# A change to a kernel

A Trainium2 kernel in Tile for eight cores. Each change is traced through the code before it is run; then its result is given, and at the end why.

## The inputs

From the reference program:

~~~python
kernel_name = 'mk_xattn_ffn_d1_seqx_r8_085450'
~~~

The reference program's inputs, by name, type and shape, before any split over the cores:

~~~text
x: bfloat16 [4, 256, 256]
ctx_1024: bfloat16 [4, 256, 128]
L0_xattn_in_proj_w: bfloat16 [256, 128]
L0_xattn_conv_w: bfloat16 [256, 1, 4]
L0_xattn_conv_b: bfloat16 [256]
L0_xattn_x_proj_w: bfloat16 [40, 256]
L0_xattn_dt_proj_w: bfloat16 [256, 8]
L0_xattn_dt_proj_b: bfloat16 [256]
L0_xattn_A_log: bfloat16 [256, 16]
L0_xattn_D: bfloat16 [256]
L0_ffn_router_w: bfloat16 [64, 256]
L0_ffn_w_gate: bfloat16 [64, 128, 256]
L0_ffn_w_up: bfloat16 [64, 128, 256]
L0_ffn_w_down: bfloat16 [64, 256, 128]
~~~

## The kernel

This version passes the check below. Parts that the changes do not touch are left out, as marked.

~~~python
import ml_dtypes
import numpy as np
import concourse.bass as bass
from concourse import mybir
from concourse.masks import make_identity
from concourse.libnrt import PhysicalAddress, get_dma_mask_from_physical, logical_to_physical_core_id
ACT = mybir.ActivationFunctionType
OP = mybir.AluOpType
BF = mybir.dt.bfloat16
F32 = mybir.dt.float32
I32 = mybir.dt.int32
ENG = mybir.EngineType
CAP = 32
def input_shard_spec():
    ab = ("core_a", "core_b")
    return {
        "x": (ab, None, None),
        "ctx_1024": (ab, None, None),
        "L0_xattn_dt_proj_w": ("hbm", None),
        "L0_xattn_dt_proj_b": ("hbm",),
        "L0_xattn_A_log": ("hbm", None),
        "L0_xattn_D": ("hbm",),
    }
def route(arm, rank):
    dst = logical_to_physical_core_id(arm.logical - arm.logical % 8 + rank)
    return PhysicalAddress.from_phys(dst), get_dma_mask_from_physical(int(arm) % 128, dst)
def kernel(tc, ins, outs):
    nc = tc.nc
    V, S, G, T = nc.vector, nc.scalar, nc.gpsimd, nc.tensor
    out = outs[0]
    pid = nc.vector.partition_id()
    half = pid % 2
    other = 1 - half
# ... lines 34 to 41 left out
    c_iot = nc.inline_tensor(bf(np.tile(np.repeat(np.arange(CAP) + 1.0, 8)[None, :], (128, 1))), name="c_iot")
# ... lines 43 to 46 left out
    ) as PS:
        def sb(shape, dt, name):
            return P.tile(shape, dt, name=name)
        def bank(tag, dt=F32, bufs=None):
            return PS.tile([128, 512 if dt == F32 else 1024], dt, name=tag, tag=tag, bufs=bufs)
# ... lines 52 to 55 left out
        xp2 = sb([128, 2, 256], BF, "xp2")
# ... lines 57 to 64 left out
        E = sb([128, 2048], BF, "E")
# ... lines 66 to 72 left out
        ld = nc.sync.dma_start
        ldg = nc.gpsimd.dma_start
        ldg(out=ctx[:], in_=ins["ctx_1024"][0].rearrange("(c p) d -> p c d", p=128))
        make_identity(nc, idb[:])
        idn = idb[:]
        ones = sb([128, 1], BF, "ones")
        G.memset(ones[:], 1.0)
# ... lines 80 to 84 left out
        def warm(n, cols=512):
            dum = PS.tile([128, 512], F32, name="dum", tag="D", bufs=1)
            for _ in range(n):
                T.matmul(dum[:, 0:cols], zero[:, 0:128], zero[:, 0:cols], start=True, stop=True)
        scr = sb([128, 16], BF, "scr")
        V.memset(scr[:, bass.ds(half, 1)], 0.0)
        V.memset(scr[:, bass.ds(other, 1)], 0.0)
        warm(4)
        hT = sb([128, 259], BF, "hT")
        G.memset(hT[:, 0:3], 0.0)
        ldg(out=cbias[:], in_=ins["L0_xattn_conv_b"].rearrange("(c p) -> p c", p=128), allow_slow_non_contiguous=True)
        ldg(out=dtb[:], in_=ins["L0_xattn_dt_proj_b"].rearrange("(p o) -> p o", o=1))
        ldg(out=dsk[:], in_=ins["L0_xattn_D"].rearrange("(p o) -> p o", o=1))
        ld(out=cw[:], in_=ins["L0_xattn_conv_w"].rearrange("(c p) o k -> p c (o k)", p=128))
        ld(out=inw[:], in_=ins["L0_xattn_in_proj_w"].rearrange("(c p) d -> p c d", p=128))
        ld(out=alog[:], in_=ins["L0_xattn_A_log"][:, :])
        ld(out=dtw[:], in_=ins["L0_xattn_dt_proj_w"][:, :])
        ld(out=xp[:], in_=ins["L0_xattn_x_proj_w"][:, :])
        ld(out=rw[:], in_=ins["L0_ffn_router_w"][:, :])
        ld(out=E[:], in_=c_exp[:])
        ld(out=xp2[:], in_=ins["x"][0].rearrange("(s p) d -> p s d", s=2))
        ld(out=cst[:], in_=c_cst[:])
        ld(out=iot_[:], in_=c_iot[:])
        own = bass.ds(nc.sync.partition_id() * 8, 8)
        ld(out=wgn[:], in_=ins["L0_ffn_w_gate"][own].rearrange("e i h -> i e h"))
        ld(out=wun[:], in_=ins["L0_ffn_w_up"][own].rearrange("e i h -> i e h"))
        for c in range(2):
            ld(out=wdn[:, c], in_=ins["L0_ffn_w_down"][own, c * 128 : c * 128 + 128, :].rearrange("e p i -> p e i"))
        yg = [sb([128, 128], BF, f"yg{c}") for c in range(2)]
        yr = sb([128, 128], BF, "yr")
        xnb = sb([128, 256], BF, "xnb")
        xna = sb([128, 8, 256], BF, "xna")
        pcs = [sb([128, 8, 8], BF, f"pcs{c}") for c in range(2)]
        pcr = [sb([128, 8, 8], BF, f"pcr{c}") for c in range(2)]
        part = [[sb([128, 8, 128], BF, "pA")], [sb([128, 8, 64], BF, f"pB{j}") for j in range(2)]]
        rp = [[sb([128, 8, 128], BF, "rA")], [sb([128, 8, 64], BF, f"rB{j}") for j in range(2)]]
        fina = [sb([128, 4, 256], BF, f"fina{th}") for th in range(2)]
        spr = sb([128, 128], BF, "spr")
        spb = sb([128, 128], BF, "spb")
        spa = sb([128, 256], F32, "spa")
        G.memset(spb[:], 0.0)
        eps = sb([128, 1], F32, "eps")
        G.memset(eps[:], 1e-5)
        make_identity(nc, idf[:])
        NDA = 5
        dA = [sb([128, 2, 256], F32, f"dA{k}") for k in range(NDA)]
        for k in range(NDA):
            G.memset(dA[k][:, :, 0:1], 0.0)
        for th in range(2):
            G.memset(fina[th][:], 0.0)
        with tc.collective(
            replica_groups=[list(range(8))],
            shared_outs=[yr[:], xna[:], pcr[0][:], pcr[1][:], *[t[:] for t in rp[0] + rp[1]], spr[:], *[t[:] for t in fina]],
            sems=10,
        ) as cc:
            s_y, s_x, s_p, s_c, s_r0, s_r1, s_r2, s_s, s_f0, s_f1 = cc.sems
            def send(dst, src_of, sem, rank_of):
                for arm in tc.SwitchCoreId([ENG.Pool], n=128):
                    r = arm.logical % 8
                    to = rank_of(r)
                    if to is not None:
                        pa, mask = route(arm, to)
                        cc.remote_dma(dst(r), src_of(r), remote_sem=sem, pid=pa.pnc, routing_id=pa.rid, dma_engine_mask=mask)
            dgD = sb([128, 128], BF, "dgD")
            G.tensor_scalar(out=dgD[:], in0=idn, scalar1=dsk[:], scalar2=None, op0=OP.mult)
            S.preload_act_table_set("natural_log_exp_and_others")
            aneg = sb([128, 16], BF, "aneg")
            aexp = sb([128, 16], F32, "aexp")
            S.activation(aexp[:], alog[:], ACT.Exp)
            S.activation(aneg[:], aexp[:], ACT.Copy, scale=-1.0)
            S.preload_act_table_set("silu_and_others")
            dg = [sb([128, 4, 128], BF, f"dg{c}") for c in range(2)]
            for c in range(2):
                for k in range(4):
                    V.tensor_scalar(out=dg[c][:, k], in0=idn, scalar1=cw[:, c, k : k + 1], scalar2=None, op0=OP.mult)
            wk = sb([128, 2, 4, 128], BF, "wk")
            px = [bank("B"), bank("B")]
            pw = [bank("A"), bank("A")]
            ph = bank("T", BF)
            pt = bank("T", BF)
            dwT = sb([8, 128], BF, "dwT")
            warm(5, 128)
            T.matmul(pw[0][:], inw[:, 0], dg[0][:].rearrange("p k e -> p (k e)"), start=True, stop=True)
            for c in range(2):
                T.transpose(ph[:, c * 128 : c * 128 + 128], ctx[:, c], idn)
            T.matmul(pw[1][:], inw[:, 1], dg[1][:].rearrange("p k e -> p (k e)"), start=True, stop=True)
            T.transpose(pt[0:8, 128:256], dtw[:], idn)
            V.tensor_copy(out=hT[:, 3:259], in_=ph[:, 0:256])
            for k in range(0, 4, 2):
                V.tensor_copy(out=wk[:, 0, k : k + 2].rearrange("p k e -> p (k e)"), in_=pw[0][:, k * 128 : k * 128 + 256])
            S.activation(wk[:, 1].rearrange("p k e -> p (k e)"), pw[1][:], ACT.Copy)
            V.tensor_copy(out=dwT[:], in_=pt[0:8, 128:256])
            EA = sb([128, 2048], BF, "EA")
            def ea(eng, lo, hi):
                eng.tensor_tensor(
                    out=EA[:, lo * 16 : hi * 16].rearrange("p (d n) -> p d n", n=16),
                    in0=E[:, lo * 16 : hi * 16].rearrange("p (d n) -> p d n", n=16),
                    in1=aneg[:].unsqueeze(1).to_broadcast([128, hi - lo, 16]),
                    op=OP.mult,
                )
# ... lines 185 to 228 left out
            BC = sb([128, 2, 256], BF, "BC")
# ... lines 230 to 250 left out
            wdT = sb([128, 8, 256], BF, "wdT")
            def tr_gu(src, dst, kc, es, eng):
                p = bank("T", BF)
                n = len(es)
                for k, e in enumerate(es):
                    T.transpose(p[:, k * 128 : k * 128 + 128], src[:, e, kc * 128 : kc * 128 + 128], idn)
                evict(dst[:, kc, es[0] : es[0] + n].rearrange("p e i -> p (e i)"), p[:, 0 : n * 128], eng)
            def tr_d(q):
                p = bank("T", BF)
                for k in range(4):
                    for hc in range(2):
                        T.transpose(p[:, k * 256 + hc * 128 : k * 256 + hc * 128 + 128], wdn[:, hc, 4 * q + k], idn)
                return wdT[:, 4 * q : 4 * q + 4].rearrange("p e h -> p (e h)"), p[:]
            def evict(dst, src, eng):
                if eng == "S":
                    S.activation(dst, src, ACT.Copy)
                else:
                    V.tensor_copy(out=dst, in_=src)
            NCH = 8
            yps = PS.tile([128, 2, 128], F32, name="yps", tag="Y", bufs=1)
            state = {}
            def front(ch):
# ... lines 273 to 279 left out
                db = W.tile([128, 2, 256], BF, name="db", bufs=5)
# ... lines 281 to 284 left out
                else:
                    dU = W.tile([128, 2, 256], BF, name="dU", bufs=3)
# ... lines 287 to 290 left out
            def scan(ch):
                da, db = state[ch]
                st = W.tile([128, 2, 256], BF, name="st", bufs=5)
                for ks in (slice(0, 1), slice(1, 2)) if ch == 0 else (slice(0, 2),):
                    V.tensor_tensor_scan(
                        out=st[:, ks].rearrange("p k l -> p (k l)"), data0=da[:, ks].rearrange("p k l -> p (k l)"),
                        data1=db[:, ks].rearrange("p k l -> p (k l)"), initial=0.0, op0=OP.mult, op1=OP.add,
                    )
                state[ch] = st
            def back(ch, eng):
                m = W.tile([128, 2, 256], BF, name="m", bufs=4)
                eng.tensor_tensor(out=m[:], in0=state[ch][:], in1=BC[:, 1:2, :].to_broadcast([128, 2, 256]), op=OP.mult)
                state[ch] = m
            def back_mm(ch, last=False):
                m = state[ch]
                for k in range(2):
                    g = 2 * ch + k
                    for h in range(2):
                        T.matmul(
                            yps[:, h, 8 * g : 8 * g + 8], m[:, k, h * 128 : h * 128 + 128], s8,
                            start=False, stop=last and k == 1, skip_group_check=True,
                        )
# ... lines 313 to 358 left out
            back_mm(2)
            warm(1)
            tr_gu(wgn, wgT, 0, hi, "S")
            warm(1)
            scan(6)
            back(4, V)
            back(5, G)
            back_mm(3)
            warm(4)
            tr_gu(wgn, wgT, 1, lo, "S")
            back_mm(4)
            warm(1)
            G.tensor_tensor(out=sz[:], in0=xc[:], in1=gz[:], op=OP.mult)
            scan(7)
            back(6, V)
            prw = bank("A")
            for c in range(2):
                T.transpose(prw[:, c * 64 : c * 64 + 64], rwc[:, c * 128 : c * 128 + 128], idf[0:64, 0:64])
            rwT = sb([128, 2, 64], F32, "rwT")
            S.activation(rwT[:].rearrange("p c e -> p (c e)"), prw[:, 0:128], ACT.Copy)
            back_mm(5)
            psz = bank("A", BF)
            for h in range(2):
                T.transpose(psz[:, h * 128 : h * 128 + 128], sz[:, h * 128 : h * 128 + 128], idn)
            S.activation(szT[:], psz[:, 0:256], ACT.Copy)
            back_mm(6)
            back(7, V)
            back_mm(7, True)
            tr_gu(wgn, wgT, 1, hi, "S")
            tr_gu(wun, wuT, 0, list(range(8)), "S")
            warm(1)
            for c, h in ((1, other), (0, half)):
                V.tensor_tensor(
                    out=yg[c][:], in0=yps[:, bass.ds(h, 1), :].rearrange("p a d -> p (a d)"), in1=szT[:, bass.ds(h * 128, 128)], op=OP.mult
                )
            send(lambda r: yr[:], lambda r: yg[1][:], s_y, lambda r: r ^ 1)
            cc.wait_inc(s_y, 16, acquire=[yr[:]])
            xh = sb([128, 2, 128], F32, "xh")
            pxn = [bank("B"), bank("B")]
            st2 = sb([128, 2, 6], F32, "st2")
            x1T = sb([128, 2, 128], F32, "x1T")
            plg = PS.tile([128, 512], F32, name="plg", tag="Y", bufs=1)
            def resid(c):
                y = yr if c else yg[0]
                V.tensor_tensor(out=xh[:, c], in0=xr[:, bass.ds((other if c else half) * 128, 128)], in1=y[:], op=OP.add)
                T.transpose(pxn[c][:, 0:128], xh[:, c], idf[:])
            resid(0)
            warm(1)
            V.bn_stats(out=st2[:, 0], in_=xh[:, 0])
            resid(1)
            V.tensor_copy(out=x1T[:, 0], in_=pxn[0][:, 0:128])
            T.matmul(plg[:, 0:64], x1T[:, 0], rwT[:, 0], start=True, stop=False)
            V.bn_stats(out=st2[:, 1], in_=xh[:, 1])
            mv2 = sb([128, 2], F32, "mv2")
            rs2 = sb([128, 1], F32, "rs2")
            V.bn_aggr(out=mv2[:], in_=st2[:].rearrange("p c s -> p (c s)"))
            V.tensor_copy(out=x1T[:, 1], in_=pxn[1][:, 0:128])
            S.activation(rs2[:], mv2[:, 1:2], ACT.Ln, bias=eps[:])
            S.activation(rs2[:], rs2[:], ACT.Exp, scale=-0.5)
            T.matmul(plg[:, 0:64], x1T[:, 1], rwT[:, 1], start=False, stop=True)
            lg = plg[:, 0:64]
            tr_gu(wun, wuT, 1, list(range(8)), "S")
            wd0 = tr_d(0)
            V.tensor_scalar(
                out=xnb[:], in0=xh[:].rearrange("p c d -> p (c d)"), scalar1=mv2[:, 0:1], scalar2=rs2[:], op0=OP.subtract, op1=OP.mult
            )
            cc.remote_dma_broadcast_einops(xna[:], xnb[:], remote_sem=s_x, repeat="R t h -> S t R h")
            m8 = sb([128, 8], F32, "m8")
            V.max(out=m8[:], in_=lg)
            rep = sb([128, 64], F32, "rep")
            V.match_replace(out=rep[:], in_to_replace=m8[:], in_values=lg, imm_value=-3.0e38)
            sel = sb([128, 64], BF, "sel")
            V.tensor_tensor(out=sel[:], in0=rep[:], in1=lg, op=OP.not_equal)
            ppos = bank("A")
            T.matmul(ppos[:, 0:64], tri, sel[:], start=True, stop=True)
            T.matmul(ppos[0:1, 64:128], ones[:], sel[:], start=True, stop=True)
            cnt = sb([1, 64], F32, "cnt")
            nmx = sb([128, 1], F32, "nmx")
            V.scalar_tensor_tensor(out=nmx[:], in0=m8[:, 0:1], scalar=-1.0, in1=rs2[:], op0=OP.mult, op1=OP.mult)
            V.scalar_tensor_tensor(
                out=pcs[0][:], in0=ppos[:, 0:64].rearrange("p (s e) -> p s e", e=8), scalar=1.0,
                in1=sel[:].rearrange("p (s e) -> p s e", e=8), op0=OP.add, op1=OP.mult,
            )
            cc.remote_dma_broadcast_einops(pcr[0][:], pcs[0][:], remote_sem=s_p, rearrange="R t S e -> S t R e")
            ex = sb([128, 64], F32, "ex")
            sm = sb([128, 1], F32, "sm")
            S.activation(ex[:], lg, ACT.Exp, bias=nmx[:], scale=rs2[:], accum_out=sm[:])
            S.preload_act_table_set("silu_and_others")
            evict(*wd0, "V")
            S.activation(cnt[:], ppos[0:1, 64:128], ACT.Copy)
            V.reciprocal(out=sm[:], in_=sm[:])
            V.scalar_tensor_tensor(
                out=pcs[1][:], in0=ex[:].rearrange("p (s e) -> p s e", e=8), scalar=sm[:],
                in1=sel[:].rearrange("p (s e) -> p s e", e=8), op0=OP.mult, op1=OP.mult,
            )
            cc.remote_dma_broadcast_einops(pcr[1][:], pcs[1][:], remote_sem=s_c, rearrange="R t S e -> S t R e")
            wd1 = tr_d(1)
            warm(2)
            cc.wait_inc(s_p, 16, acquire=[pcr[0][:]])
            cc.wait_inc(s_x, 16, acquire=[xna[:]])
            cc.wait_inc(s_c, 16, acquire=[pcr[1][:]])
            oh = sb([128, 8, CAP, 8], BF, "oh")
            ohw = sb([128, 8, CAP, 8], BF, "ohw")
            xg = sb([128, 2, 2, 8, 4, CAP], BF, "xg")
            hm = sb([128, 2, 8, 4, CAP], BF, "hm")
            pwT = sb([128, 2, 8, 128], BF, "pwT")
            def onehot(r0, r1):
                rs = slice(r0, r1, 2)
                n = len(range(r0, r1, 2))
                V.tensor_tensor(
                    out=oh[:, rs], in0=iot.unsqueeze(1).to_broadcast([128, n, CAP, 8]),
                    in1=pcr[0][:, rs].unsqueeze(2).to_broadcast([128, n, CAP, 8]), op=OP.is_equal,
                )
            def onehot_w(th):
                rs = slice(th, 8, 2)
                G.tensor_tensor(
                    out=ohw[:, rs], in0=oh[:, rs], in1=pcr[1][:, rs].unsqueeze(2).to_broadcast([128, 4, CAP, 8]), op=OP.mult
                )
            def gather(k, eng):
                r = 2 * (k % 4) + k // 4
                pg = bank("BABATYDB"[k], bufs=1 if k in (5, 6) else None)
                for kc in range(2):
                    T.matmul(
                        pg[:, kc * 256 : kc * 256 + 256], xna[:, r, (kc ^ r % 2) * 128 : (kc ^ r % 2) * 128 + 128], oh[:, r].rearrange("p s e -> p (s e)"),
                        start=True, stop=True,
                    )
                src = pg[:].rearrange("p (k s e) -> p k e s", k=2, e=8)
                dst = xg[:, :, k // 4, :, k % 4, :]
                if eng == "S":
                    S.activation(dst, src, ACT.Copy)
                else:
                    V.tensor_copy(out=dst, in_=src)
            def experts(rh, qs=(0, 1)):
                for q in qs:
                    pg = bank("A")
                    pu = bank("B")
                    for wt, p in ((wgT, pg), (wuT, pu)):
                        for j in range(4):
                            e = 4 * q + j
                            for kc in range(2):
                                T.matmul(
                                    p[:, j * 128 : j * 128 + 128], wt[:, kc, e], xg[:, kc, rh, e].rearrange("p r s -> p (r s)"),
                                    start=kc == 0, stop=kc == 1,
                                )
                    sg = W.tile([128, 512], BF, name="sg", bufs=2)
                    S.activation(sg[:], pg[:], ACT.Silu)
                    V.tensor_tensor(
                        out=hm[:, rh, 4 * q : 4 * q + 4].rearrange("p e r s -> p (e r s)"), in0=sg[:], in1=pu[:], op=OP.mult
                    )
            def scatter_w(rh):
                p = bank("T", BF)
                for q in range(2):
                    for k in range(4):
                        for j in range(4):
                            o = (q * 4 + k) * 128
                            T.transpose(p[32 * j : 32 * j + 32, o : o + 128], ohw[:, 2 * k + rh, :, 4 * q + j], idn, tile_position=(0, 32 * j))
                src = p[:].rearrange("p (q k t) -> p q k t", q=2, k=4)
                if rh:
                    V.tensor_copy(out=pwT[:, :, 4 * rh : 4 * rh + 4], in_=src)
                else:
                    S.activation(pwT[:, :, 4 * rh : 4 * rh + 4], src, ACT.Copy)
            def down(r, tag, eng):
                py = bank(tag, bufs=1 if tag in "YD" else None)
                for q in range(2):
                    for j in range(4):
                        e = 4 * q + j
                        T.matmul(
                            py[32 * j : 32 * j + 32, q * 256 : q * 256 + 256], hm[:, r // 4, e, r % 4, :], wdT[:, e],
                            start=True, stop=True, tile_position=(0, 32 * j),
                        )
                ys = W.tile([128, 512], BF, name="ys", bufs=8)
                if len(eng) == 2:
                    for q in range(2):
                        evict(ys[:, q * 256 : q * 256 + 256], py[:, q * 256 : q * 256 + 256], eng[q])
                else:
                    evict(ys[:], py[:], eng)
                return ys
            def combine(th, o, w, tags, engs):
                for k, (t, eng) in enumerate(zip(tags, engs)):
                    n = 4 // len(tags)
                    pc = bank(t, bufs=1 if t in "YD" else None)
                    for b in range(n):
                        for q in range(2):
                            T.matmul(
                                pc[:, b * 2 * w : b * 2 * w + 2 * w], pwT[:, q, 4 * th + n * k + b],
                                yss[4 * th + n * k + b][:, q * 256 : q * 256 + 256].rearrange("p (c h) -> p c h", c=2)[:, :, o : o + w],
                                start=q == 0, stop=q == 1,
                            )
                    p = part[th][o // 64][:, 2 * n * k : 2 * n * k + 2 * n]
                    evict(p.rearrange("p s h -> p (s h)"), pc[:, 0 : 2 * n * w], eng)
            def exchange(th, j):
                cc.remote_dma_broadcast_einops(
                    rp[th][j][:], part[th][j][:], remote_sem=(s_r0, s_r1, s_r2)[th + j], rearrange="R t S h -> S t R h"
                )
            def total(th, j, tag):
                pf = bank(tag)
                w = 128 if th == 0 else 64
                for r in range(8):
                    T.matmul(pf[:, 0:w], idn, rp[th][j][:, r], start=r == 0, stop=r == 7)
                V.tensor_tensor(out=fina[th][:, 0, j * 64 : j * 64 + w], in0=pf[:, 0:w], in1=xres[:, th, j * 64 : j * 64 + w], op=OP.add)
            def spill(acc):
                key = sb([1, 64], F32, "key")
                eid = sb([1, 64], I32, "eid")
                top = sb([1, 32], F32, "top")
                topi = sb([1, 32], I32, "topi")
                ov = sb([1, 64], F32, "ov")
                nov = sb([1, 1], F32, "nov")
                novi = sb([1, 1], I32, "novi")
                G.iota(eid[:], pattern=[[1, 64]], base=0, channel_multiplier=0)
                V.tensor_copy(out=key[:], in_=eid[:])
                V.scalar_tensor_tensor(out=key[:], in0=cnt[:], scalar=64.0, in1=key[:], op0=OP.mult, op1=OP.add)
                for k in range(4):
                    V.max(out=top[:, 8 * k : 8 * k + 8], in_=key[:])
                    V.match_replace(out=key[:], in_to_replace=top[:, 8 * k : 8 * k + 8], in_values=key[:], imm_value=-1.0)
                V.tensor_copy(out=topi[:], in_=top[:])
                V.tensor_scalar(out=topi[:], in0=topi[:], scalar1=63, scalar2=None, op0=OP.bitwise_and)
                V.tensor_scalar(out=ov[:], in0=cnt[:], scalar1=float(CAP), scalar2=None, op0=OP.is_gt)
                V.tensor_reduce(out=nov[:], in_=ov[:], op=OP.add, axis=mybir.AxisListType.X)
                V.tensor_copy(out=novi[:], in_=nov[:])
                cov = sb([128, 64], F32, "cov")
                V.scalar_tensor_tensor(
                    out=cov[:], in0=pcs[0][:].rearrange("p s e -> p (s e)"), scalar=float(CAP), in1=pcs[1][:].rearrange("p s e -> p (s e)"),
                    op0=OP.is_gt, op1=OP.mult,
                )
                xnn = sb([128, 256], BF, "xnn")
                for c, h in enumerate((half, other)):
                    V.tensor_copy(out=xnn[:, bass.ds(h * 128, 128)], in_=xnb[:, c * 128 : c * 128 + 128])
                xnT = sb([128, 2, 128], BF, "xnT")
                p = bank("T", BF)
                for c in range(2):
                    T.transpose(p[:, c * 128 : c * 128 + 128], xnn[:, c * 128 : c * 128 + 128], idn)
                V.tensor_copy(out=xnT[:].rearrange("p c t -> p (c t)"), in_=p[:, 0:256])
                n = nc.values_load(novi[0:1, 0:1], min_val=1, max_val=31, skip_runtime_bounds_check_because="1024 pairs, over 32 each")
                ws = sb([128, 3, 256], BF, "ws")
                wsT = sb([128, 3, 2, 128], BF, "wsT")
                hs = sb([128, 128], BF, "hs")
                with tc.For_i(0, n, 1) as i:
                    e = nc.values_load(topi[0:1, bass.ds(i, 1)], min_val=0, max_val=63, skip_runtime_bounds_check_because="six bits")
                    ld(out=ws[:, 0], in_=ins["L0_ffn_w_gate"][bass.ds(e, 1)].rearrange("a i h -> i (a h)"))
                    ld(out=ws[:, 1], in_=ins["L0_ffn_w_up"][bass.ds(e, 1)].rearrange("a i h -> i (a h)"))
                    ld(
                        out=ws[:, 2].rearrange("p (c i) -> p c i", c=2),
                        in_=ins["L0_ffn_w_down"][bass.ds(e, 1)].rearrange("a (c p) i -> p (a c) i", p=128),
                    )
                    p = bank("T", BF)
                    for k in range(3):
                        for c in range(2):
                            T.transpose(p[:, (2 * k + c) * 128 : (2 * k + c) * 128 + 128], ws[:, k, c * 128 : c * 128 + 128], idn)
                    S.activation(wsT[:].rearrange("p k c i -> p (k c i)"), p[:, 0:768], ACT.Copy)
                    pg = bank("A")
                    for k in range(2):
                        for c in range(2):
                            T.matmul(pg[:, k * 128 : k * 128 + 128], wsT[:, k, c], xnT[:, c], start=c == 0, stop=c == 1)
                    S.activation(hs[:], pg[:, 0:128], ACT.Silu)
                    V.tensor_tensor(out=hs[:], in0=hs[:], in1=pg[:, 128:256], op=OP.mult)
                    py = bank("B")
                    T.matmul(py[:, 0:256], hs[:], wsT[:, 2].rearrange("p c h -> p (c h)"), start=True, stop=True)
                    V.scalar_tensor_tensor(
                        out=acc[:], in0=py[:, 0:256], scalar=cov[:, bass.ds(e, 1)], in1=acc[:], op0=OP.mult, op1=OP.add
                    )
            onehot(0, 4)
            onehot(4, 8)
            onehot_w(0)
            gather(0, "S")
            gather(1, "S")
            onehot(1, 8)
            onehot_w(1)
            for k in range(2, 8):
                gather(k, "VS"[k % 2])
            evict(*wd1, "V")
            experts(0)
            scatter_w(0)
            experts(1)
            xres = sb([128, 2, 128], F32, "xres")
            for c, h in enumerate((half, other)):
                V.tensor_tensor(
                    out=xres[:, bass.ds(h, 1), :].rearrange("p s d -> p (s d)"),
                    in0=xp2[:, bass.ds(h, 1), bass.ds(half * 128, 128)].rearrange("p s d -> p (s d)"), in1=yg[c][:], op=OP.add,
                )
            mx = sb([1, 8], F32, "mx")
            V.max(out=mx[:], in_=cnt[:])
            most = sb([1, 1], I32, "most")
            V.tensor_copy(out=most[:], in_=mx[:, 0:1])
            yss = [down(0, "Y", "S"), down(1, "D", "V"), down(2, "Y", "S"), down(3, "D", "V")]
            scatter_w(1)
            yss += [down(4, "A", "S"), down(5, "B", "V"), down(6, "A", "S"), down(7, "B", "V")]
            combine(0, 0, 128, "TY", "SV")
            exchange(0, 0)
            combine(1, 0, 64, "TD", "SV")
            exchange(1, 0)
            combine(1, 64, 64, "AB", "SV")
            exchange(1, 1)
            nmost = nc.values_load(most[0:1, 0:1], min_val=0, max_val=128, skip_runtime_bounds_check_because="a count of 128 tokens")
            with tc.If(nmost > CAP):
                V.memset(spa[:], 0.0)
                spill(spa)
                own, far = (spa[:, bass.ds(h * 128, 128)] for h in (half, other))
                xo = xres[:, bass.ds(half, 1), :].rearrange("p s d -> p (s d)")
                V.tensor_tensor(out=xo, in0=xo, in1=own, op=OP.add)
                V.tensor_copy(out=spb[:], in_=far)
            send(lambda r: spr[:], lambda r: spb[:], s_s, lambda r: r ^ 1)
            cc.wait_inc(s_s, 16, acquire=[spr[:]])
            for s_r, t in ((s_r0, rp[0][0]), (s_r1, rp[1][0]), (s_r2, rp[1][1])):
                cc.wait_inc(s_r, 16, acquire=[t[:]])
            warm(2)
            xo = xres[:, bass.ds(other, 1), :].rearrange("p s d -> p (s d)")
            V.tensor_tensor(out=xo, in0=xo, in1=spr[:], op=OP.add)
            total(0, 0, "A")
            total(1, 0, "B")
            total(1, 1, "A")
            pieces = ((0, 0, 128, s_f0), (1, 0, 64, s_f1), (1, 64, 64, s_f1))
            for arm in tc.SwitchCoreId([ENG.Pool], n=128):
                r = arm.logical % 8
                if r:
                    pa, mask = route(arm, 0)
                    for th, o, w, sem in pieces:
                        cc.remote_dma(
                            fina[th][:, r // 2, r % 2 * 128 + o : r % 2 * 128 + o + w], fina[th][:, 0, o : o + w],
                            remote_sem=sem, pid=pa.pnc, routing_id=pa.rid, dma_engine_mask=mask,
                        )
            rows = out[:, :, :].rearrange("b (s p) f -> p s b f", s=2)
            for th, sem in ((0, s_f0), (1, s_f1)):
                for arm in tc.SwitchCoreId([ENG.Pool], n=128):
                    if arm.logical % 8 == 0:
                        me = int(arm) % 128
                        n = 0
                        for r in range(1, 8):
                            src = logical_to_physical_core_id(arm.logical + r)
                            n += (1 + th) * get_dma_mask_from_physical(src, me).bit_count()
                        cc.wait_inc(sem, n, acquire=[fina[th][:]])
                nc.sync.dma_start(out=rows[:, th], in_=fina[th][:])
~~~

## The check

Each version is built for the chip and then run in the instruction-level simulator with its race detector on. The run must end, and the outputs must be finite and agree with the reference within bounds. A version can fail by a data race, a semaphore race, a deadlock, NaN or inf, wrong values, a read of memory that it has not written, or a refusal by the build. The simulator fills memory that was never written with NaN and refuses most reads of bytes that still belong to an earlier tile. Tile gives a tile its slot at its first write; tiles of one tag take their slots in the order in which the code first writes them, while other ready work may be reordered; a deadlock over slots is found when the kernel is built. The race detector takes semaphore waits and drains, with what follows from them, as order. Queue order serves between TensorE's matmuls and transposes, except in the row-tile case below; on another engine it does not order a compute instruction's write after an earlier compute instruction's read, whatever the distance. It also counts as data races, when nothing orders them, two engines on one PSUM bank and 32-partition quadrant, reads included; two matmuls from different row tiles of one tiling mode into one bank and quadrant; and two Pool instructions in which different Q7 cores both read or both write the same 16 partitions, the cores being counted from each operand's start partition. A wait on an engine's compute instruction covers its earlier compute instructions. Most reads of SBUF or PSUM bytes last written under another tensor's name are refused, padding included.

## Change 1, to the kernel above

~~~diff
--- before.py
+++ after.py
@@ -123,6 +123,7 @@
         spb = sb([128, 128], BF, "spb")
         spa = sb([128, 256], F32, "spa")
         G.memset(spb[:], 0.0)
+        G.memset(spa[:], 0.0)
         eps = sb([128, 1], F32, "eps")
         G.memset(eps[:], 1e-5)
         make_identity(nc, idf[:])
@@ -405,6 +406,12 @@
             resid(0)
             warm(1)
             V.bn_stats(out=st2[:, 0], in_=xh[:, 0])
+            xres = sb([128, 2, 128], F32, "xres")
+            for c, h in enumerate((half, other)):
+                V.tensor_tensor(
+                    out=xres[:, bass.ds(h, 1), :].rearrange("p s d -> p (s d)"),
+                    in0=xp2[:, bass.ds(h, 1), bass.ds(half * 128, 128)].rearrange("p s d -> p (s d)"), in1=yg[c][:], op=OP.add,
+                )
             resid(1)
             V.tensor_copy(out=x1T[:, 0], in_=pxn[0][:, 0:128])
             T.matmul(plg[:, 0:64], x1T[:, 0], rwT[:, 0], start=True, stop=False)
@@ -432,7 +439,6 @@
             ppos = bank("A")
             T.matmul(ppos[:, 0:64], tri, sel[:], start=True, stop=True)
             T.matmul(ppos[0:1, 64:128], ones[:], sel[:], start=True, stop=True)
-            cnt = sb([1, 64], F32, "cnt")
             nmx = sb([128, 1], F32, "nmx")
             V.scalar_tensor_tensor(out=nmx[:], in0=m8[:, 0:1], scalar=-1.0, in1=rs2[:], op0=OP.mult, op1=OP.mult)
             V.scalar_tensor_tensor(
@@ -444,8 +450,11 @@
             sm = sb([128, 1], F32, "sm")
             S.activation(ex[:], lg, ACT.Exp, bias=nmx[:], scale=rs2[:], accum_out=sm[:])
             S.preload_act_table_set("silu_and_others")
+            mx = sb([1, 8], F32, "mx")
+            V.max(out=mx[:], in_=ppos[0:1, 64:128])
+            most = sb([1, 1], I32, "most")
+            V.tensor_copy(out=most[:], in_=mx[:, 0:1])
             evict(*wd0, "V")
-            S.activation(cnt[:], ppos[0:1, 64:128], ACT.Copy)
             V.reciprocal(out=sm[:], in_=sm[:])
             V.scalar_tensor_tensor(
                 out=pcs[1][:], in0=ex[:].rearrange("p (s e) -> p s e", e=8), scalar=sm[:],
@@ -454,6 +463,72 @@
             cc.remote_dma_broadcast_einops(pcr[1][:], pcs[1][:], remote_sem=s_c, rearrange="R t S e -> S t R e")
             wd1 = tr_d(1)
             warm(2)
+            def spill(acc):
+                cnt = sb([1, 64], F32, "cnt")
+                V.tensor_copy(out=cnt[:], in_=ppos[0:1, 64:128])
+                key = sb([1, 64], F32, "key")
+                eid = sb([1, 64], I32, "eid")
+                top = sb([1, 32], F32, "top")
+                topi = sb([1, 32], I32, "topi")
+                ov = sb([1, 64], F32, "ov")
+                nov = sb([1, 1], F32, "nov")
+                novi = sb([1, 1], I32, "novi")
+                G.iota(eid[:], pattern=[[1, 64]], base=0, channel_multiplier=0)
+                V.tensor_copy(out=key[:], in_=eid[:])
+                V.scalar_tensor_tensor(out=key[:], in0=cnt[:], scalar=64.0, in1=key[:], op0=OP.mult, op1=OP.add)
+                for k in range(4):
+                    V.max(out=top[:, 8 * k : 8 * k + 8], in_=key[:])
+                    V.match_replace(out=key[:], in_to_replace=top[:, 8 * k : 8 * k + 8], in_values=key[:], imm_value=-1.0)
+                V.tensor_copy(out=topi[:], in_=top[:])
+                V.tensor_scalar(out=topi[:], in0=topi[:], scalar1=63, scalar2=None, op0=OP.bitwise_and)
+                V.tensor_scalar(out=ov[:], in0=cnt[:], scalar1=float(CAP), scalar2=None, op0=OP.is_gt)
+                V.tensor_reduce(out=nov[:], in_=ov[:], op=OP.add, axis=mybir.AxisListType.X)
+                V.tensor_copy(out=novi[:], in_=nov[:])
+                cov = sb([128, 64], F32, "cov")
+                V.scalar_tensor_tensor(
+                    out=cov[:], in0=pcs[0][:].rearrange("p s e -> p (s e)"), scalar=float(CAP), in1=pcs[1][:].rearrange("p s e -> p (s e)"),
+                    op0=OP.is_gt, op1=OP.mult,
+                )
+                xnn = sb([128, 256], BF, "xnn")
+                for c, h in enumerate((half, other)):
+                    V.tensor_copy(out=xnn[:, bass.ds(h * 128, 128)], in_=xnb[:, c * 128 : c * 128 + 128])
+                xnT = sb([128, 2, 128], BF, "xnT")
+                p = bank("B", BF)
+                for c in range(2):
+                    T.transpose(p[:, c * 128 : c * 128 + 128], xnn[:, c * 128 : c * 128 + 128], idn)
+                V.tensor_copy(out=xnT[:].rearrange("p c t -> p (c t)"), in_=p[:, 0:256])
+                n = nc.values_load(novi[0:1, 0:1], min_val=1, max_val=31, skip_runtime_bounds_check_because="1024 pairs, over 32 each")
+                ws = sb([128, 3, 256], BF, "ws")
+                wsT = sb([128, 3, 2, 128], BF, "wsT")
+                hs = sb([128, 128], BF, "hs")
+                with tc.For_i(0, n, 1) as i:
+                    e = nc.values_load(topi[0:1, bass.ds(i, 1)], min_val=0, max_val=63, skip_runtime_bounds_check_because="six bits")
+                    ld(out=ws[:, 0], in_=ins["L0_ffn_w_gate"][bass.ds(e, 1)].rearrange("a i h -> i (a h)"))
+                    ld(out=ws[:, 1], in_=ins["L0_ffn_w_up"][bass.ds(e, 1)].rearrange("a i h -> i (a h)"))
+                    ld(
+                        out=ws[:, 2].rearrange("p (c i) -> p c i", c=2),
+                        in_=ins["L0_ffn_w_down"][bass.ds(e, 1)].rearrange("a (c p) i -> p (a c) i", p=128),
+                    )
+                    p = bank("T", BF)
+                    for k in range(3):
+                        for c in range(2):
+                            T.transpose(p[:, (2 * k + c) * 128 : (2 * k + c) * 128 + 128], ws[:, k, c * 128 : c * 128 + 128], idn)
+                    S.activation(wsT[:].rearrange("p k c i -> p (k c i)"), p[:, 0:768], ACT.Copy)
+                    pg = bank("A")
+                    for k in range(2):
+                        for c in range(2):
+                            T.matmul(pg[:, k * 128 : k * 128 + 128], wsT[:, k, c], xnT[:, c], start=c == 0, stop=c == 1)
+                    S.activation(hs[:], pg[:, 0:128], ACT.Silu)
+                    V.tensor_tensor(out=hs[:], in0=hs[:], in1=pg[:, 128:256], op=OP.mult)
+                    py = bank("B")
+                    T.matmul(py[:, 0:256], hs[:], wsT[:, 2].rearrange("p c h -> p (c h)"), start=True, stop=True)
+                    V.scalar_tensor_tensor(
+                        out=acc[:], in0=py[:, 0:256], scalar=cov[:, bass.ds(e, 1)], in1=acc[:], op0=OP.mult, op1=OP.add
+                    )
+            nmost = nc.values_load(most[0:1, 0:1], min_val=0, max_val=128, skip_runtime_bounds_check_because="a count of 128 tokens")
+            with tc.If(nmost > CAP):
+                spill(spa)
+                V.tensor_copy(out=spb[:], in_=spa[:, bass.ds(other * 128, 128)])
             cc.wait_inc(s_p, 16, acquire=[pcr[0][:]])
             cc.wait_inc(s_x, 16, acquire=[xna[:]])
             cc.wait_inc(s_c, 16, acquire=[pcr[1][:]])
@@ -556,66 +631,16 @@
                 for r in range(8):
                     T.matmul(pf[:, 0:w], idn, rp[th][j][:, r], start=r == 0, stop=r == 7)
                 V.tensor_tensor(out=fina[th][:, 0, j * 64 : j * 64 + w], in0=pf[:, 0:w], in1=xres[:, th, j * 64 : j * 64 + w], op=OP.add)
-            def spill(acc):
-                key = sb([1, 64], F32, "key")
-                eid = sb([1, 64], I32, "eid")
-                top = sb([1, 32], F32, "top")
-                topi = sb([1, 32], I32, "topi")
-                ov = sb([1, 64], F32, "ov")
-                nov = sb([1, 1], F32, "nov")
-                novi = sb([1, 1], I32, "novi")
-                G.iota(eid[:], pattern=[[1, 64]], base=0, channel_multiplier=0)
-                V.tensor_copy(out=key[:], in_=eid[:])
-                V.scalar_tensor_tensor(out=key[:], in0=cnt[:], scalar=64.0, in1=key[:], op0=OP.mult, op1=OP.add)
-                for k in range(4):
-                    V.max(out=top[:, 8 * k : 8 * k + 8], in_=key[:])
-                    V.match_replace(out=key[:], in_to_replace=top[:, 8 * k : 8 * k + 8], in_values=key[:], imm_value=-1.0)
-                V.tensor_copy(out=topi[:], in_=top[:])
-                V.tensor_scalar(out=topi[:], in0=topi[:], scalar1=63, scalar2=None, op0=OP.bitwise_and)
-                V.tensor_scalar(out=ov[:], in0=cnt[:], scalar1=float(CAP), scalar2=None, op0=OP.is_gt)
-                V.tensor_reduce(out=nov[:], in_=ov[:], op=OP.add, axis=mybir.AxisListType.X)
-                V.tensor_copy(out=novi[:], in_=nov[:])
-                cov = sb([128, 64], F32, "cov")
-                V.scalar_tensor_tensor(
-                    out=cov[:], in0=pcs[0][:].rearrange("p s e -> p (s e)"), scalar=float(CAP), in1=pcs[1][:].rearrange("p s e -> p (s e)"),
-                    op0=OP.is_gt, op1=OP.mult,
-                )
-                xnn = sb([128, 256], BF, "xnn")
-                for c, h in enumerate((half, other)):
-                    V.tensor_copy(out=xnn[:, bass.ds(h * 128, 128)], in_=xnb[:, c * 128 : c * 128 + 128])
-                xnT = sb([128, 2, 128], BF, "xnT")
-                p = bank("T", BF)
-                for c in range(2):
-                    T.transpose(p[:, c * 128 : c * 128 + 128], xnn[:, c * 128 : c * 128 + 128], idn)
-                V.tensor_copy(out=xnT[:].rearrange("p c t -> p (c t)"), in_=p[:, 0:256])
-                n = nc.values_load(novi[0:1, 0:1], min_val=1, max_val=31, skip_runtime_bounds_check_because="1024 pairs, over 32 each")
-                ws = sb([128, 3, 256], BF, "ws")
-                wsT = sb([128, 3, 2, 128], BF, "wsT")
-                hs = sb([128, 128], BF, "hs")
-                with tc.For_i(0, n, 1) as i:
-                    e = nc.values_load(topi[0:1, bass.ds(i, 1)], min_val=0, max_val=63, skip_runtime_bounds_check_because="six bits")
-                    ld(out=ws[:, 0], in_=ins["L0_ffn_w_gate"][bass.ds(e, 1)].rearrange("a i h -> i (a h)"))
-                    ld(out=ws[:, 1], in_=ins["L0_ffn_w_up"][bass.ds(e, 1)].rearrange("a i h -> i (a h)"))
-                    ld(
-                        out=ws[:, 2].rearrange("p (c i) -> p c i", c=2),
-                        in_=ins["L0_ffn_w_down"][bass.ds(e, 1)].rearrange("a (c p) i -> p (a c) i", p=128),
-                    )
-                    p = bank("T", BF)
-                    for k in range(3):
-                        for c in range(2):
-                            T.transpose(p[:, (2 * k + c) * 128 : (2 * k + c) * 128 + 128], ws[:, k, c * 128 : c * 128 + 128], idn)
-                    S.activation(wsT[:].rearrange("p k c i -> p (k c i)"), p[:, 0:768], ACT.Copy)
-                    pg = bank("A")
-                    for k in range(2):
-                        for c in range(2):
-                            T.matmul(pg[:, k * 128 : k * 128 + 128], wsT[:, k, c], xnT[:, c], start=c == 0, stop=c == 1)
-                    S.activation(hs[:], pg[:, 0:128], ACT.Silu)
-                    V.tensor_tensor(out=hs[:], in0=hs[:], in1=pg[:, 128:256], op=OP.mult)
-                    py = bank("B")
-                    T.matmul(py[:, 0:256], hs[:], wsT[:, 2].rearrange("p c h -> p (c h)"), start=True, stop=True)
-                    V.scalar_tensor_tensor(
-                        out=acc[:], in0=py[:, 0:256], scalar=cov[:, bass.ds(e, 1)], in1=acc[:], op0=OP.mult, op1=OP.add
-                    )
+            def give(pieces):
+                for arm in tc.SwitchCoreId([ENG.Pool], n=128):
+                    r = arm.logical % 8
+                    if r:
+                        pa, mask = route(arm, 0)
+                        for th, o, w, sem in pieces:
+                            cc.remote_dma(
+                                fina[th][:, r // 2, r % 2 * 128 + o : r % 2 * 128 + o + w], fina[th][:, 0, o : o + w],
+                                remote_sem=sem, pid=pa.pnc, routing_id=pa.rid, dma_engine_mask=mask,
+                            )
             onehot(0, 4)
             onehot(4, 8)
             onehot_w(0)
@@ -626,56 +651,32 @@
             for k in range(2, 8):
                 gather(k, "VS"[k % 2])
             evict(*wd1, "V")
+            send(lambda r: spr[:], lambda r: spb[:], s_s, lambda r: r ^ 1)
+            cc.wait_inc(s_s, 16, acquire=[spr[:]])
             experts(0)
             scatter_w(0)
-            experts(1)
-            xres = sb([128, 2, 128], F32, "xres")
-            for c, h in enumerate((half, other)):
-                V.tensor_tensor(
-                    out=xres[:, bass.ds(h, 1), :].rearrange("p s d -> p (s d)"),
-                    in0=xp2[:, bass.ds(h, 1), bass.ds(half * 128, 128)].rearrange("p s d -> p (s d)"), in1=yg[c][:], op=OP.add,
-                )
-            mx = sb([1, 8], F32, "mx")
-            V.max(out=mx[:], in_=cnt[:])
-            most = sb([1, 1], I32, "most")
-            V.tensor_copy(out=most[:], in_=mx[:, 0:1])
-            yss = [down(0, "Y", "S"), down(1, "D", "V"), down(2, "Y", "S"), down(3, "D", "V")]
-            scatter_w(1)
-            yss += [down(4, "A", "S"), down(5, "B", "V"), down(6, "A", "S"), down(7, "B", "V")]
+            experts(1, (0,))
+            for h, sp in ((half, spa[:, bass.ds(half * 128, 128)]), (other, spr[:])):
+                xo = xres[:, bass.ds(h, 1), :].rearrange("p s d -> p (s d)")
+                V.tensor_tensor(out=xo, in0=xo, in1=sp, op=OP.add)
+            yss = [down(0, "Y", "S"), down(1, "D", "V"), down(2, "A", "S"), down(3, "B", "V")]
+            experts(1, (1,))
             combine(0, 0, 128, "TY", "SV")
             exchange(0, 0)
+            scatter_w(1)
+            yss += [down(4, "D", "S"), down(5, "A", "V"), down(6, "B", "S"), down(7, "Y", "V")]
             combine(1, 0, 64, "TD", "SV")
             exchange(1, 0)
             combine(1, 64, 64, "AB", "SV")
             exchange(1, 1)
-            nmost = nc.values_load(most[0:1, 0:1], min_val=0, max_val=128, skip_runtime_bounds_check_because="a count of 128 tokens")
-            with tc.If(nmost > CAP):
-                V.memset(spa[:], 0.0)
-                spill(spa)
-                own, far = (spa[:, bass.ds(h * 128, 128)] for h in (half, other))
-                xo = xres[:, bass.ds(half, 1), :].rearrange("p s d -> p (s d)")
-                V.tensor_tensor(out=xo, in0=xo, in1=own, op=OP.add)
-                V.tensor_copy(out=spb[:], in_=far)
-            send(lambda r: spr[:], lambda r: spb[:], s_s, lambda r: r ^ 1)
-            cc.wait_inc(s_s, 16, acquire=[spr[:]])
-            for s_r, t in ((s_r0, rp[0][0]), (s_r1, rp[1][0]), (s_r2, rp[1][1])):
-                cc.wait_inc(s_r, 16, acquire=[t[:]])
-            warm(2)
-            xo = xres[:, bass.ds(other, 1), :].rearrange("p s d -> p (s d)")
-            V.tensor_tensor(out=xo, in0=xo, in1=spr[:], op=OP.add)
+            cc.wait_inc(s_r0, 16, acquire=[rp[0][0][:]])
             total(0, 0, "A")
+            give(((0, 0, 128, s_f0),))
+            cc.wait_inc(s_r1, 16, acquire=[rp[1][0][:]])
+            cc.wait_inc(s_r2, 16, acquire=[rp[1][1][:]])
             total(1, 0, "B")
             total(1, 1, "A")
-            pieces = ((0, 0, 128, s_f0), (1, 0, 64, s_f1), (1, 64, 64, s_f1))
-            for arm in tc.SwitchCoreId([ENG.Pool], n=128):
-                r = arm.logical % 8
-                if r:
-                    pa, mask = route(arm, 0)
-                    for th, o, w, sem in pieces:
-                        cc.remote_dma(
-                            fina[th][:, r // 2, r % 2 * 128 + o : r % 2 * 128 + o + w], fina[th][:, 0, o : o + w],
-                            remote_sem=sem, pid=pa.pnc, routing_id=pa.rid, dma_engine_mask=mask,
-                        )
+            give(((1, 0, 64, s_f1), (1, 64, 64, s_f1)))
             rows = out[:, :, :].rearrange("b (s p) f -> p s b f", s=2)
             for th, sem in ((0, s_f0), (1, s_f1)):
                 for arm in tc.SwitchCoreId([ENG.Pool], n=128):
~~~

### Trace

**Step 1. Hunks in order.**
- `G.memset(spa[:], 0.0)` joins the early Pool memsets (128 partitions, 256 fp32).
- The `xres` block moves between the two `resid` calls; it reads `xp2` and `yg[0..1]`.
- `cnt` and its ScalarE copy out of `ppos` go; `mx` and `most` are now computed by VectorE from `ppos[0:1, 64:128]` (tag A).
- `spill`, `nmost` and the `tc.If` move before the waits on s_p, s_x and s_c; `cnt` is made inside; the `xnn` transposes go from tag T to tag B.
- `give` replaces the final piece loop.
- The s_s send and wait move before `experts(0)`; `experts(1)` is split; `spa` and `spr` are both added to `xres` always; tags of `down` change; combines, `scatter_w(1)` and exchanges are reordered.
- The tail waits s_r0, totals, gives s_f0, then waits s_r1 and s_r2, totals and gives s_f1.

**Step 2. Are all bytes of `spa` and `spb` written when the If is not taken?** `G.memset(spa[:], 0.0)` covers [128, 256], and `G.memset(spb[:], 0.0)` stands. Untaken, the `half` columns of `spa` add zeros and zeros are sent. Taken, `acc[:] = py * cov + acc` starts from the zeros, and `spb` takes the `other` half. Both memsets start at partition 0 with 128 partitions, so each Q7 core keeps its own 16 and no pair of cores shares a range. Closed.

**Step 3. Does `xres` read valid data, and with the right halves?** `yg[0]` is written for `half` and `yg[1]` for `other` by the loop `((1, other), (0, half))`; the moved loop pairs c=0 with `half` and c=1 with `other`. `xp2` was loaded by sync. The send of `yg[1]` only reads it, so a second reader is harmless. The name `xres` is created before `total` is called. Closed.

**Step 4. Is the spill sum the same arithmetic?** Old: `xres[half] += spa[half]` under the If, `xres[other] += spr`. New: the pairs `(half, spa[half])` and `(other, spr)`, outside the If. The sender's far half is `spa[other]`, and for its pair partner (r ^ 1) that is the partner's `half`. The partner, however, adds `spr` at its own `other`. This seemed a mismatch; it is tested in the next step.

**Step 5. Correction on the halves.** The old code sent `far = spa[other]` and added `spr` at `xres[other]` too, with `other` there an index of the middle (token-half s) dimension: `xres` is [128, s, d] where d is this core's half of the columns, while `spa` is indexed by columns. The core keeps columns `half` for its own tokens, s = `half`; its partner's tokens are s = `other`, and the partner's far columns are this core's `half` columns. So `spr` belongs at s = `other`. The formula is right in itself, and adding before `total` is what `total` needs, since it reads `xres[:, th, ...]`. Closed.

**Step 6. VectorE reading `ppos`.** `V.max(out=mx[:], in_=ppos[0:1, 64:128])` has one PSUM input, fp32, 64 values, partition 0; the output goes to SBUF with eight values. Columns 64:128 of partition 0 were written by the `ones` matmul. Both matmuls have start=True in one bank, columns 0:64 and 64:128; by the Trainium skill's PSUM page first_mm clears bits, not data, so the first result stays and neither accumulates. `spill` copies the same row to `cnt` before using it. Every remaining reader of `ppos` is VectorE; TensorE's writes are earlier accesses of the same tile. Closed.

**Step 7. PSUM slots at the If.** Y and D ask for bufs=1; A, B and T have pairs alive at once (`pw`, `px`, `ph`/`pt`), so at least two each, and 3·2+2 = 8 banks exactly. At the If, T holds `wd1`, evicted only after the gathers. The loop's `p = bank("T", BF)` needs one slot: `wd0` was evicted by `evict(*wd0, "V")` before `wd1` was traced. One T slot is free, and the body has only one T tile, read by the `wsT` copy. The pre-loop `p` in T would have been released too, but now uses B: `pxn[0]` and `pxn[1]` were last read by the `x1T` copies, so B is free. `py` takes the other B. A: `ppos` may hold one slot; `psz` is released after `szT`; `pg` takes that. No tile inside waits for a reader after the If.

**Step 8. Does `ppos` block later A tiles?** Its last reader is the `cnt` copy inside the If. `gather(1)` asks for A after the If, and the copy does not depend on a gather. How the builder places a release whose last accessor is conditional is not printed; the wait it needs points backwards only. No cycle.

**Step 9. Slots in the new expert order.** `gather` ends with tags T(4), Y(5), D(6), B(7); `wd1` is evicted by V. `experts(0)`: A,B,A,B. `scatter_w(0)`: T. `experts(1,(0,))`: A,B. `down(0)` Y, `down(1)` D, `down(2)` A, `down(3)` B: these read `hm[:, 0]` for all eight e, written by `experts(0)`. `experts(1,(1,))`: A,B. `combine(0)`: T,Y; it needs `pwT[:, :, 0:4]` and `yss[0..3]`, both made. `scatter_w(1)`: T. `down(4)` D, 5 A, 6 B, 7 Y: these need `hm[:, 1]` for both q, made. `combine(1)`: T,D then A,B, with `yss[4..7]`. Every tile's reader follows it directly, and `ys` has eight buffers for eight tiles. `"YD"` requests pass bufs=1. No slot waits on a later first write.

**Step 10. Column and row tiles.** `down` uses `tile_position=(0, 32 * j)` with 128 rows: one row tile, different column quadrants. The same holds for `scatter_w` transposes. A and B are now interleaved with full-array matmuls only in other tiles, never one live bank. Closed.

**Step 11. Early s_s exchange.** Each core sends `spb` after its If and waits 16 once on s_s. The partner's send depends on its own `ppos`, `xnb`, `pcs` and weights, none of which waits for s_s. No cross-core cycle. `spr` has no earlier access, and the V addition follows the acquire. One increment source per semaphore, so no ambiguity. The loop's barriers affect only local engines; incoming broadcasts raise the collective's semaphores.

**Step 12. The tail.** s_r0, s_r1, s_r2 are each waited once with their own `rp`. `total(0,0)` reads only `rp[0][0]`. `give` sends one piece on s_f0, two on s_f1; rank 0 expects `(1 + th) * bits` each. Early s_f0 writes reach rank 0's `fina[0][:, r//2, r%2*128 ...]`: r=1 lands at [0, 128:256], r=2 at [1, 0:128], r=7 at [3, 128:256], while rank 0's own `total` writes [0, 0:128]. Disjoint; the memsets precede the collective.

**Step 13. ScalarE in the moved If.** `Silu` and `Copy` run after the silu table preload; the last `Exp` precedes it. `pcs[1]`, read by `cov`, is written just before. Closed.

**Step 14. Weighing.** No fault was followed to a failure. The riskiest new access is the `ppos` row read inside the If with `wd1` live in T; it is closed by `evict(*wd0, "V")` freeing T and by `p = bank("B", BF)`. What remains is the conditional release of `ppos`. The forecast is a pass.

Verdict before the run: it passes the check (chance of passing: 80 in 100).

### Result

The version passed the check.

## Why change 1 passed

A near version deadlocked:

~~~text
concourse.bass_interp.DeadlockException: Deadlock detected!
Tile T_810 (needed by I-778, BassTileConditionalBlock from kernel.py::529) is waiting for a slot of tag 'T' (without tag= or offset=, a tile's tag is its name) of pool 'ps' (bufs=2); only 1 of that tag's slots is held (by T_759), but this control-flow block can't start until as many are free as its body uses.
If the tiles on a line above must be live at the same time, raise bufs= for their tag or give some of them another tag.
Core 0, ins I-865, InstRemoteWaitInc from kernel.py::532 deadlocked waiting for instruction I-778, BassTileConditionalBlock from kernel.py::529 to start in instruction I-865
[cut]
~~~

From that version to this one:

~~~diff
--- before.py
+++ after.py
@@ -494,5 +494,5 @@
                     V.tensor_copy(out=xnn[:, bass.ds(h * 128, 128)], in_=xnb[:, c * 128 : c * 128 + 128])
                 xnT = sb([128, 2, 128], BF, "xnT")
-                p = bank("T", BF)
+                p = bank("B", BF)
                 for c in range(2):
                     T.transpose(p[:, c * 128 : c * 128 + 128], xnn[:, c * 128 : c * 128 + 128], idn)
~~~

The place most easily broken was the T tag at the moved `with tc.If(nmost > CAP):`. Just before it stands `wd1 = tr_d(1)`, whose bank is only released by `evict(*wd1, "V")`, after the gathers and so after the If. Tag T has two slots, and one is held across the block.

The message states the deciding rule: a control-flow block "can't start until as many are free as its body uses". In the passing version the body uses one T slot: `p = bank("T", BF)` in the `For_i`. One is free, so the block starts.

The near version also took the first `p`, for the `xnn` transposes, from T. It reported that `T_810` waited for a slot of tag 'T' (bufs=2) with only 1 held, by `T_759`. That `T_759` is the `wd1` bank is likely from the code's order; the message gives no source line for it. The held slot is freed only after the block, and the block needs both slots, so it never starts. `p = bank("B", BF)` removes that need: the last B users before the If, `pxn[0]` and `pxn[1]`, have their last reads in the `x1T` copies, ahead of the If, so B's slots can come free without anything after it.

On a chip. No chip run of this version is shown, and a pass in the simulator leaves that open.

The trace in hindsight. Step 7 decided it: one T slot held by `wd1`, one free, one T tile in the body. One clause there is false: "The pre-loop `p` in T would have been released too". The near version had it in T and deadlocked, because the block needs both T slots free before it starts; release inside the block does not help. Step 14's "with `wd1` live in T" names the right lines without that rule, and wrongly offers them as what closes the `ppos` read, whose bank is of tag A.

Step 8 rested on a guess about conditional release; the run settles that no slot deadlock follows from `ppos`. Step 11's "waits 16 once on s_s" holds no engine: `cc.wait_inc` declares the count, and the later accesses to `spr` wait. Its "One increment source per semaphore" fits s_s, to which only the pair partner sends; each broadcast semaphore gathers counts from all eight cores. Its conclusion stands.

To carry over. When a conditional block moves to where a PSUM tile stays live across it, compare, for each tag whose live tiles its body does not touch, the slots its body uses with those free at its start, since the block cannot begin until that many are free.
